# Start-up rescheduling: split query-weight load, key-weight rounding on the scalar engine, later LoRA and FFN weight loads, fewer maxima chunks before the main cycles

A Trainium2 kernel in raw Bass, reviewed for correctness before it was run.

## The reference

~~~python
import numpy as np
import jax
import jax.numpy as jnp
def _softmax(x, axis=-1):
    return jax.nn.softmax(x, axis=axis)
def _gelu(x):
    return jax.nn.gelu(x, approximate=True)
def _silu(x):
    return jax.nn.silu(x)
def _sigmoid(x):
    return jax.nn.sigmoid(x)
def _layernorm(x, axis=-1, eps=1e-05):
    m = jnp.mean(x, axis=axis, keepdims=True)
    v = jnp.var(x, axis=axis, keepdims=True)
    return (x - m) / jnp.sqrt(v + eps)
def _scatter_add(tgt, idx, src, axis=0):
    return tgt.at[idx].add(src)
def _segment_sum(src, seg, n):
    return jax.ops.segment_sum(src, seg, n)
kernel_name = 'mk_seq_postln_d1_jaxref_r8_7c0e26'
def setup_inputs(seed: int=0):
    np.random.seed(seed)
    _w = jnp.asarray
    def _L0_attn_setup():
        import jax, jax.numpy as jnp
        import numpy as np
        B, T, D = (1, 256, 512)
        H, G = (32, 8)
        HD = D // H
        REP = H // G
        KV_DIM = 2 * HD * G
        key = jax.random.key(seed)
        k0, k1, k2, k3 = jax.random.split(key, 4)
        x = jax.random.normal(k0, (B, T, D), dtype=jnp.float32)
        Wq = jax.random.normal(k1, (D, D), dtype=jnp.float32) * 0.02
        Wkv = jax.random.normal(k2, (D, KV_DIM), dtype=jnp.float32) * 0.02
        Wo = jax.random.normal(k3, (D, D), dtype=jnp.float32) * 0.02
        bo = jnp.zeros((D,), dtype=jnp.float32)
        return {'x': x, 'Wq': Wq, 'Wkv': Wkv, 'Wo': Wo, 'bo': bo}
    _L0_attn_in = _L0_attn_setup()
    def _L0_ffn_setup():
        import jax, jax.numpy as jnp
        import numpy as np
        B_, S, D_IN, D_OUT = (4, 256, 512, 512)
        N, RANK, ALPHA = (8, 16, 32)
        SCALE = ALPHA / RANK
        key = jax.random.key(seed)
        kx, ka, kb, kw, kbias = jax.random.split(key, 5)
        x = jax.random.normal(kx, (B_, S, D_IN), dtype=jnp.float32)
        lora_A = jax.random.normal(ka, (N, RANK, D_IN), dtype=jnp.float32) * (1.0 / np.sqrt(D_IN))
        lora_B = jax.random.normal(kb, (N, D_OUT, RANK), dtype=jnp.float32) * (1.0 / np.sqrt(RANK))
        W = jax.random.normal(kw, (D_OUT, D_IN), dtype=jnp.float32) * (1.0 / np.sqrt(D_IN))
        bias = jax.random.normal(kbias, (D_OUT,), dtype=jnp.float32) * 0.01
        lora_weights = jnp.full((N,), 1.0 / N, dtype=jnp.float32)
        return {'x': x, 'lora_A': lora_A, 'lora_B': lora_B, 'W': W, 'bias': bias, 'lora_weights': lora_weights}
    _L0_ffn_in = _L0_ffn_setup()
    _d = {'L0_attn_x': _L0_attn_in['x'], 'L0_attn_Wq': _L0_attn_in['Wq'], 'L0_attn_Wkv': _L0_attn_in['Wkv'], 'L0_attn_Wo': _L0_attn_in['Wo'], 'L0_attn_bo': _L0_attn_in['bo'], 'L0_ffn_lora_A': _L0_ffn_in['lora_A'], 'L0_ffn_lora_B': _L0_ffn_in['lora_B'], 'L0_ffn_W': _L0_ffn_in['W'], 'L0_ffn_bias': _L0_ffn_in['bias'], 'L0_ffn_lora_weights': _L0_ffn_in['lora_weights']}
    _x0 = _d['L0_attn_x']
    _d['L0_attn_x'] = jax.random.normal(jax.random.fold_in(jax.random.key(seed), 1), (1, 1024, 512), dtype=_x0.dtype)
    del _x0
    return _d
def reference(L0_attn_x, L0_attn_Wq, L0_attn_Wkv, L0_attn_Wo, L0_attn_bo, L0_ffn_lora_A, L0_ffn_lora_B, L0_ffn_W, L0_ffn_bias, L0_ffn_lora_weights):
    def _L0_attn_ref(x, Wq, Wkv, Wo, bo):
        import jax, jax.numpy as jnp
        import numpy as np
        B, T, D = (1, 256, 512)
        H, G = (32, 8)
        HD = D // H
        REP = H // G
        KV_DIM = 2 * HD * G
        b, t, d = x.shape
        q = jnp.dot(x, Wq).reshape(b, t, H, HD).transpose(0, 2, 1, 3)
        kv = jnp.dot(x, Wkv).reshape(b, t, G, 2, HD).transpose(2, 3, 0, 1, 4)
        k, v = (kv[:, 0], kv[:, 1])
        k = jnp.broadcast_to(k[:, :, None], (G, b, REP, t, HD)).reshape(b, H, t, HD)
        v = jnp.broadcast_to(v[:, :, None], (G, b, REP, t, HD)).reshape(b, H, t, HD)
        scores = jnp.einsum('bhqd,bhkd->bhqk', q, k)
        causal = jnp.triu(jnp.ones((t, t), dtype=bool), 1)
        scores = jnp.where(causal[None, None], -jnp.inf, scores)
        weights = jax.nn.softmax(scores * (1.0 / HD ** 0.5), axis=-1)
        ctx = jnp.einsum('bhqk,bhkd->bhqd', weights, v)
        ctx = ctx.transpose(0, 2, 1, 3).reshape(b, t, d)
        return jnp.dot(ctx, Wo) + bo
    def _L0_ffn_ref(x, lora_A, lora_B, W, bias, lora_weights):
        import jax, jax.numpy as jnp
        import numpy as np
        B_, S, D_IN, D_OUT = (4, 256, 512, 512)
        N, RANK, ALPHA = (8, 16, 32)
        SCALE = ALPHA / RANK
        h = jnp.einsum('bsd,nrd->nbsr', x, lora_A)
        coef = (SCALE * lora_weights)[:, None, None]
        lora_out = jnp.einsum('nbsr,nor->bso', h, lora_B * coef)
        base = jnp.einsum('bsd,od->bso', x, W) + bias
        return base + lora_out
    x = L0_attn_x
    x = _layernorm(x + _L0_attn_ref(x, L0_attn_Wq, L0_attn_Wkv, L0_attn_Wo, L0_attn_bo), axis=-1)
    x = _layernorm(x + _L0_ffn_ref(x, L0_ffn_lora_A, L0_ffn_lora_B, L0_ffn_W, L0_ffn_bias, L0_ffn_lora_weights), axis=-1)
    return x
_drawn_inputs = setup_inputs
def setup_inputs(seed=0):
    import zlib
    import numpy as np
    out = dict(_drawn_inputs(seed))
    spreads = {'L0_attn_bo': (0.0, 0.1), 'L0_ffn_lora_weights': (0.125, 0.2)}
    factors = {'L0_attn_Wq': 8.0, 'L0_attn_Wkv': 3.362, 'L0_attn_Wo': 3.759, 'L0_ffn_bias': 8.0}
    for name, (base, spread) in spreads.items():
        noise = np.random.default_rng([zlib.crc32(name.encode()), seed]).standard_normal(out[name].shape)
        drawn = base * np.exp(spread * noise) if base else spread * noise
        out[name] = jnp.asarray(drawn.astype(out[name].dtype))
    for name, factor in factors.items():
        out[name] = (out[name] * factor).astype(out[name].dtype)
    return out
~~~

## The kernel before

This version passed the check below.

Parts that the change does not touch are left out, as marked.

~~~python
import numpy as np
import concourse.bass as bass
from concourse import mybir
from contextlib import ExitStack
F32 = mybir.dt.float32
F32R = mybir.dt.float32r
BF16 = mybir.dt.bfloat16
ACT = mybir.ActivationFunctionType
ALU = mybir.AluOpType
AX = mybir.AxisListType.X
P = 128
LOWEST = -3.0e38
EPS = 1e-5
ONE_ONE = float(np.array([0x3F803F80], np.uint32).view(np.float32)[0])
ALPHA = 32
def postln_kernel(nc, x, wq, wkv, wo, bo, lora_a, lora_b, w, bias, lora_w, out):
    _, T, D = x.shape
    N_LORA, RANK, _ = lora_a.shape
    HD = 16
    H = D // HD
    G = wkv.shape[1] // (2 * HD)
    REP = H // G
    NC = D // P
    NT = T // P
    HT = T // 2
    TB = HT // P
    KD = G * HD
    HC = P // HD
    SCALE = 1.0 / HD ** 0.5
    LORA_SCALE = ALPHA / RANK
    assert KD == P and N_LORA * RANK == P and D == HT == 512 and REP == 4 and NC == TB == 4
    NPART = 3
    ROWS = 6 * HD
    NROW = ROWS + NPART
    NU = 2 * G
    CYCLES = [(u, kb) for u in range(NU) for kb in range(TB * (1 + u // G))]
    FIRST = [CYCLES.index((u, 0)) for u in range(NU)]
    NCYC = len(CYCLES)
    LEAD = 3
    SLOTS = 5
    NP_BUF = 3
# ... lines 42 to 48 left out
    CHUNKS = []
# ... lines 50 to 54 left out
    UNIT_CHUNKS = [sum(1 for ch in CHUNKS if ch[0] < u) for u in range(NU + 1)]
# ... lines 56 to 60 left out
    COST = [0]
# ... lines 62 to 65 left out
    ROWS_AT = {rows_cycle(u): u for u in range(1, NU)}
    def score_width(cyc):
        u, kb = CYCLES[cyc]
        return HT - max(0, kb - TB * half_of(u)) * P
    SCORE_BANKS = [0]
    for c in range(NCYC):
        SCORE_BANKS.append(SCORE_BANKS[-1] + len(heads_in_banks(score_width(c))))
    PLAN_A = [(("xT", 0, c), 0) for c in range(NC)]
    PLAN_A += [(("K", 0, 0), 0), (("Q", 0, 0), 0), (("V", 0, 0), 0), (("Q", 0, 1), 0), (("VT", 0, 0), 0)]
    PLAN_A += [(("xT", 1, c), 0) for c in range(NC)]
    PLAN_A += [(("Q", 0, 2), 5), (("K", 1, 0), 11), (("V", 1, 0), 15), (("Q", 0, 3), 20), (("VT", 1, 0), 22)]
    JOBS = [job for job, _ in PLAN_A]
    NJOB_A = len(JOBS)
    ROWS0_AFTER = 15
    LATER = [("Q", 1, c) for c in range(NC)] + [("bT", 0, 0)] + [("WE", 0, c) for c in range(NC)]
    JOBS += LATER
    JOB = {job: n for n, job in enumerate(JOBS)}
    RING = 4
    BLOCK_CYCLES = 2 * 2 * TB
    BY_ACT = ("V", "VT")
    PROJ = [j for j in JOBS if j[0] in ("K", "Q")]
    PROJ_A = sum(1 for j in JOBS[:NJOB_A] if j in PROJ)
# ... lines 88 to 93 left out
    DVE_KINDS = ("xT", "K", "Q", "bT", "WE")
    HIGH_KINDS = ("xT", "K", "Q", "WE")
    STEPS = [(kind, b, 0) for b in range(TB) for kind in ("T1a", "T1b", "T2", "WO", "T3", "FF")]
    FILL = dict(zip((3, 7, 11, 15, 18, 19, 23, 27, 30), LATER))
# ... lines 98 to 103 left out
    POOL_AT = {c + 1: [("low", PROJ.index(job))] for c, job in FILL.items() if job in PROJ}
    for b in range(TB):
        POOL_AT.setdefault(4 * b + 9, []).append(("x", b))
        POOL_AT.setdefault(4 * b + 19, []).append(("wo", b))
        POOL_AT.setdefault(FIRST[G] + b, []).append(("x", TB + b))
        c = [c for c, job in FILL.items() if job == ("WO", b, 0)][0] + 2
        while (c - FIRST[G]) % (2 * TB) not in (0, 1, 2):
            c += 1
        POOL_AT.setdefault(c, []).append(("bias", b))
    WO_HIGH_AT = [4 * c + 17 for c in range(NC)]
    PE_FILL = {"T1a": 520, "T1b": 520, "T2": 520, "T3": 520, "bT": 520, "WE": 1700}
    DVE_FILL = {"T1a": 700, "T1b": 700, "T2": 600, "T3": 600, "bT": 600, "WE": 600, "Q": 950, "WO": 1850, "FF": 1850}
    def pe_time(c):
        kind = FILL[c][0] if c in FILL else None
        return REP * score_width(c) * (1 + 1.1) / 2.4 + (PE_FILL.get(kind, 2600) if kind else 0)
    def dve_time(c):
        return DVE_FILL[FILL[c - 1][0]] if c - 1 in FILL else 0
    def level(chunks, cycles):
        total = COST[chunks[-1] + 1] - COST[chunks[0]]
# ... lines 123 to 126 left out
            low, high = (low, ratio) if sum(room) > total else (ratio, high)
        done, due = 0.0, []
        for r in room:
            done += r
            due.append(sum(1 for n in chunks if COST[n + 1] - COST[chunks[0]] <= done + 1))
        due[-1] = len(chunks)
        return [chunks[0] + d for d in due]
    START_UNITS = 2
    TURN = FIRST[G] - LEAD
    DUE = [UNIT_CHUNKS[START_UNITS]]
    DUE += level(range(UNIT_CHUNKS[START_UNITS], UNIT_CHUNKS[G + 1]), range(TURN))
    for u in range(G + 1, NU):
        DUE += level(range(UNIT_CHUNKS[u], UNIT_CHUNKS[u + 1]), range(FIRST[u - 1] - LEAD, FIRST[u] - LEAD))
    DUE += [len(CHUNKS)] * (NCYC + 1 - len(DUE))
    for u in range(1, NU):
        for c in range(rows_cycle(u), NCYC):
            DUE[c] = max(DUE[c], UNIT_CHUNKS[u + 1])
    def chunks_of_cycle(c):
        lot = range(DUE[c], DUE[c + 1])
        return [lot[len(lot) * q // 4:len(lot) * (q + 1) // 4] for q in range(4)]
    MAX_BANKS, ST_BANKS = 3, 3
    PV_BANK, MISC = 6, 7
# ... lines 149 to 181 left out
    LONG = ("Q", "WO", "FF")
    CHUNK_BANK, CHUNK_BEHIND, MISC_BANK, MISC_BEHIND = place_banks()
    B0 = TB
    TAIL = [("T1", 0), ("T1", 1), ("T2", 0), ("T2", 1), ("T1", 2), ("WO", 0), ("T1", 3), ("T2", 2), ("WO", 1),
            ("T2", 3), ("WO", 2), ("T3", 0), ("WO", 3), ("T3", 1), ("FF", 0), ("T3", 2), ("FF", 1), ("T3", 3),
            ("FF", 2), ("FF", 3)]
    TAIL_ACT = [("T2", 0), ("T2", 1), ("T2", 2), ("N1", 0), ("T2", 3), ("N1", 1), ("T3", 0), ("N1", 2), ("T3", 1),
                ("N1", 3), ("T3", 2), ("N2", 0), ("T3", 3), ("N2", 1), ("N2", 2), ("N2", 3)]
    TAIL_POOL = [("root", 0), ("bias", 0), ("root", 1), ("bias", 1), ("root", 2), ("root", 3), ("root", 0),
# ... lines 191 to 194 left out
    with ctx:
        def sb(name, shape, dt=F32):
            return ctx.enter_context(nc.sbuf_tensor(name, shape, dt))
        def sem(name):
            return ctx.enter_context(nc.semaphore(name))
        WIDE = SCORE_BANKS[rows_cycle(NU - 1) + 1]
        X = sb("X", [P, NT, D])
        RAW = sb("RAW", [P, NU, HT])
# ... lines 203 to 205 left out
        XT = sb("XT", [P, 2, NC, T], F32R)
        WE = XT[:, 0, :, 0:D]
        WEL = XT[:, 1, :, 0:D]
        CT = XT[:, :, :, D:D + 2 * P].rearrange("p a c (b t) -> p b a c t", b=2)
        X1T = XT[:, :, :, D + 2 * P:D + 4 * P].rearrange("p a c (b t) -> p b a c t", b=2)
        WQ = sb("WQ", [P, 2, NC, D + 2 * KD], F32R)
        QS = sb("QS", [P, SLOTS, REP, HT], BF16)
        KS = sb("KS", [P, G, T], BF16)
        VX = sb("VX", [P, NT, G, 2 * HD])
        PB = sb("PB", [P, NP_BUF, REP, HT])
# ... lines 216 to 220 left out
        Z = sb("Z", [P, HT], BF16)
        scrap = sb("scrap", [P, 2, HT], BF16)
        coef = sb("coef", [P, N_LORA])
        MX = sb("MX", [P, 2, TB, REP, 2])
        NM = sb("NM", [P, 2, TB, REP])
        NM2 = sb("NM2", [P, 2, TB, REP])
        NMP = sb("NMP", [P, 2, TB, NPART, REP], BF16)
        NMR = sb("NMR", [P, 2, HT], BF16)
# ... lines 229 to 234 left out
        TC = sb("TC", [P, 9, D])
        CTX = [TC[:, 0, :], TC[:, 1, :]]
        X1 = [TC[:, 2, :], TC[:, 3, :]]
        X1B = [TC[:, 4, :], TC[:, 5, :]]
        OUT = [TC[:, 6, :], TC[:, 7, :]]
# ... lines 240 to 250 left out
        NORM = {job: n for n, job in enumerate(norm_order)}
        PS = ctx.enter_context(nc.psum_tensor("PS", [P, 8, 512], F32))
        scr_q = nc.dram_tensor("scr_q", (2, NC, NPART, P, HT), BF16).ap()
        scr_k = nc.dram_tensor("scr_k", (2, NPART, KD, HT), BF16).ap()
        zeros = sem("zeros")
        x_in = [[sem(f"x_in{h}{c}") for c in range(NC)] for h in range(2)]
        wkv_in, wq_in, ab_in, w_in, wo_in, bo_in = (sem(n) for n in (
            "wkv_in", "wq_in", "ab_in", "w_in", "wo_in", "bo_in"))
        consts = sem("consts")
        job_done = sem("job_done")
        job_freed = sem("job_freed")
        v_read = sem("v_read")
        act_copied = sem("act_copied")
        wk_split = sem("wk_split")
        wv_high, wv_split = sem("wv_high"), sem("wv_split")
        wq_high, wq_split = sem("wq_high"), sem("wq_split")
        b_scaled = sem("b_scaled")
        wo_high, wo_split = sem("wo_high"), sem("wo_split")
        rest_split = sem("rest_split")
        parts_ready = sem("parts_ready")
        parts_out = [sem(f"parts_out{b}") for b in range(2)]
        ks_first = sem("ks_first")
        ks_in = [sem(f"ks_in{h}") for h in range(2)]
        qs_in = [sem(f"qs_in{s}") for s in range(SLOTS)]
# ... lines 275 to 309 left out
        MISC_ORDER = [("rows", 0, 0)] + [FILL[c] if c in FILL else ("rows", ROWS_AT[c], 0)
                                         for c in range(NCYC) if c in FILL or c in ROWS_AT]
        FREED_BY_JOB = set(MISC_ORDER)
# ... lines 313 to 317 left out
            return wq_raw[:, :, k * P:(k + 1) * P].rearrange("p c (j d) -> p c d j", d=HD)
        x_v = x.rearrange("a (h b p) d -> (a h) p b d", h=2, p=P)
        out_v = out.rearrange("a (b p) d -> (a b) p d", p=P)
        block = ctx.enter_context(nc.Block())
        @block.sync
        def _(sp):
            for c in range(NC):
                sp.dma_start(X[:, 0:TB, c * P:(c + 1) * P], x_v[0][:, :, c * P:(c + 1) * P]).then_inc(x_in[0][c], 16)
            sp.dma_start(wkv_raw, wkv.rearrange("(c p) n -> p c n", p=P)).then_inc(wkv_in, 16)
            sp.dma_start(wq_raw, wq.rearrange("(c p) n -> p c n", p=P)).then_inc(wq_in, 16)
            for c in range(NC):
                sp.dma_start(X[:, TB:NT, c * P:(c + 1) * P], x_v[1][:, :, c * P:(c + 1) * P]).then_inc(x_in[1][c], 16)
            sp.dma_start(bo_bc, bo.partition_broadcast(P)).then_inc(bo_in, 16)
            sp.dma_start(bias_bc[:, :], bias.partition_broadcast(P)).then_inc(bo_in, 16)
            def parts_to_dram(n):
                kind, h, c = PROJ[n]
                sp.wait_ge(parts_ready, n + 1)
                dst = scr_k[h] if kind == "K" else scr_q[h, c]
                sp.dma_start(dst.rearrange("a p t -> p a t"), parts[:, n % 2, :, :])\
                    .then_inc(parts_out[n % 2], 16)
            def parts_landed(n):
                sp.wait_ge(parts_out[n % 2], 16 * (n // 2 + 1))
            def load_keys(h, groups, landed):
                parts_landed(PROJ.index(("K", h, 0)))
                src = scr_k[h].rearrange("a (d g) t -> a d g t", g=G)[:, :, groups, :]
                for k, a in enumerate((0, 0, 0, 1, 1, 2)):
                    sp.dma_start(KS[k * HD:(k + 1) * HD, groups, h * HT:(h + 1) * HT], src[a]).then_inc(landed, 16)
            def load_queries(u):
                h, g = divmod(u, G)
                slot = u % SLOTS
                c, j0 = divmod(g * REP, HC)
                if u >= SLOTS:
                    sp.wait_ge(scores, SCORE_BANKS[FIRST[u - SLOTS + 1]])
                parts_landed(PROJ.index(("Q", h, c)))
                row = 0
# ... lines 353 to 357 left out
            def move_maxima(u):
                sp.wait_ge(nm_rows, u + 1)
                for a in range(NPART):
                    sp.dma_start(QS[ROWS + a:ROWS + a + 1, u % SLOTS, :, :], NMR[a * REP:(a + 1) * REP, u % 2, :])\
                        .then_inc(nm_in, 16)
            def store(b):
                sp.wait_ge(out_ready, b + 1)
                sp.dma_start(out_v[b], OUT[b % 2]).then_inc(out_done[b % 2], 16)
            for n in range(PROJ_A):
                if JOB[PROJ[n]] == ROWS0_AFTER + 1:
                    move_maxima(0)
                parts_to_dram(n)
                if n == 1:
                    load_keys(0, slice(0, 2), ks_first)
                    load_queries(0)
                    load_queries(1)
                    load_keys(0, slice(2, G), ks_in[0])
                if n == 2:
                    sp.dma_start(wo_raw, wo.rearrange("(c p) n -> p c n", p=P)).then_inc(wo_in, 16)
                    sp.wait_ge(wq_split, NC)
                    sp.dma_start(w_raw, w.rearrange("(c p) n -> p c n", p=P)).then_inc(w_in, 16)
                    sp.dma_start(a_raw, lora_a.rearrange("n r d -> (n r) d")).then_inc(ab_in, 16)
                    for c in range(NC):
                        sp.dma_start(b_raw[:, c, :, :], lora_b[:, c * P:(c + 1) * P, :]
                                     .rearrange("n p r -> p n r")).then_inc(ab_in, 16)
                    sp.dma_start(coef[:, :], lora_w.partition_broadcast(P)).then_inc(ab_in, 16)
                if n == 3:
                    load_queries(2)
                    load_queries(3)
                if n == 4:
                    load_queries(4)
            load_keys(1, slice(0, G), ks_in[1])
            for cyc, (u, kb) in enumerate(CYCLES):
                if kb == 0 and 1 <= u and u + SLOTS - 1 < NU:
                    load_queries(u + SLOTS - 1)
                if FILL.get(cyc) in PROJ:
                    parts_to_dram(PROJ.index(FILL[cyc]))
                if cyc in ROWS_AT:
                    move_maxima(ROWS_AT[cyc])
                if cyc - 1 in FILL and FILL[cyc - 1][0] == "FF":
                    store(FILL[cyc - 1][1])
            for b in range(TB, NT):
                store(b)
            for s in range(2):
                sp.wait_ge(out_done[s], 16 * (NT // 2))
        @block.gpsimd
        def _(pool):
            step = [0]
            def link(ins):
                step[0] += 1
                ins.then_inc(pool_step, 1)
                pool.wait_ge(pool_step, step[0])
            def constant(ins, n):
                ins.then_inc(consts, 1)
                pool.wait_ge(consts, n)
            def low_part(n):
                pool.wait_ge(rest_split, n + 1)
                s = n % 2
                nc.gpsimd.tensor_tensor(parts[:, s, 2, :], rest[:, s, :], parts[:, s, 1, :], ALU.subtract)\
# ... lines 417 to 426 left out
            def wq_low(k):
                pool.wait_ge(wq_high, k + 1)
                nc.gpsimd.tensor_tensor(wq_part(1, k), wq_part_raw(k), wq_part(0, k).bitcast(F32),
                                        ALU.subtract).then_inc(wq_split, 1)
            wq_low(0)
            wq_low(1)
            wq_low(2)
            wq_low(3)
            constant(nc.gpsimd.memset(VX[:, :, :, HD:2 * HD], 1.0), 5)
            constant(nc.gpsimd.memset(KS[ROWS:NROW, :, :].rearrange("p g t -> p (g t)").bitcast(F32), ONE_ONE), 6)
            for n in range(2, PROJ_A):
                low_part(n)
            pool.wait_ge(ab_in, 16 * (NC + 2))
            for c in range(NC):
                nc.gpsimd.tensor_tensor(b_raw[:, c, :, :], b_raw[:, c, :, :],
                                        coef[:, :].unsqueeze(2).broadcast_to([P, N_LORA, RANK]),
                                        ALU.mult).then_inc(b_scaled, 1)
            pool.wait_ge(bo_in, 32)
            def residual_input(b):
                pool.wait_ge(job_done, JOB[("xT", 1, NC - 1)] + 1)
                nc.gpsimd.tensor_tensor(X[:, b, :], X[:, b, :], bo_bc, ALU.add).then_inc(xr_ready, 1)
            def split_wo(c):
                pool.wait_ge(wo_high, c + 1)
                nc.gpsimd.tensor_tensor(WQ[:, 1, c, 0:D], wo_raw[:, c, :], WQ[:, 0, c, 0:D].bitcast(F32),
                                        ALU.subtract).then_inc(wo_split, 1)
            roots = [0]
            def root():
                n = roots[0]
                roots[0] += 1
                pool.wait_ge(ln_var, n + 1)
                s = slice(n % 4, n % 4 + 1)
                link(nc.gpsimd.tensor_scalar(mv[:, n % 4, 1:2], mv[:, n % 4, 1:2], EPS, None, ALU.add))
                link(nc.gpsimd.tensor_tensor(rstd[:, s], mv[:, n % 4, 1:2], minus_half[:, 0:1], ALU.pow))
                nc.gpsimd.tensor_scalar(shift[:, s], mv[:, n % 4, 0:1], rstd[:, s], -1.0, ALU.mult, ALU.mult)                    .then_inc(ln_root, 1)
            def add_bias(b):
                pool.wait_ge(x1_ready, b + 1)
                if b >= 2:
                    pool.wait_ge(y2_read, b - 1)
                nc.gpsimd.tensor_tensor(X1B[b % 2], X1[b % 2], bias_bc[:, :], ALU.add).then_inc(x1b_ready, 1)
            for cyc, (u, kb) in enumerate(CYCLES):
                d = kb - TB * half_of(u)
                if d >= 0:
                    for pair in range(2):
                        pool.wait_ge(probs, SCORE_BANKS[cyc] + -(-(2 * pair + 2) // heads_per_bank(score_width(cyc))))
                        blk = PB[:, cyc % NP_BUF, 2 * pair:2 * pair + 2, d * P:(d + 1) * P]
                        nc.gpsimd.affine_select(out=blk, in_=blk, compare_op=ALU.is_ge, fill=0.0, base=0,
                                                pattern=[[0, 2], [1, P]], channel_multiplier=-1)\
                            .then_inc(masked, 1)
                        if pair == 0 and cyc - 1 in FILL and FILL[cyc - 1][0] in ("WO", "FF"):
                            root()
                elif cyc - 1 in FILL and FILL[cyc - 1][0] in ("WO", "FF"):
                    root()
                for job in POOL_AT.get(cyc, []):
                    {"low": low_part, "x": residual_input, "wo": split_wo, "bias": add_bias}[job[0]](job[1])
            for kind, i in TAIL_POOL:
                if kind == "root":
                    root()
                else:
                    add_bias(B0 + i)
        @block.scalar
        def _(act):
            def act_job(n):
                kind, h, c = JOBS[n]
                if kind == "bT":
                    return
                act.wait_ge(job_done, n + 1)
                if kind == "V":
                    nc.scalar.activation(vT, job_bank(n), ACT.Copy).then_inc(v_read, 1)
                elif kind == "VT":
                    nc.scalar.activation(VX[:, h * TB:(h + 1) * TB, :, 0:HD],
                                         job_bank(n).rearrange("p (b g d) -> p b g d", b=TB, d=HD), ACT.Copy)\
                        .then_inc(v_read, 1)
                elif kind == "xT":
                    half = slice(h * HT, (h + 1) * HT)
                    nc.scalar.activation(XT[:, 0, c, half], job_bank(n), ACT.Copy).then_inc(act_copied, 1)
                elif kind == "WE":
                    nc.scalar.activation(WE[:, c, :], job_bank(n), ACT.Copy).then_inc(act_copied, 1)
                else:
                    m = PROJ.index((kind, h, c))
                    if m >= 2:
                        act.wait_ge(parts_out[m % 2], 16 * (m // 2))
                    nc.scalar.activation(parts[:, m % 2, 0, :], job_bank(n), ACT.Copy).then_inc(act_copied, 1)
            def middle_part(n):
                act.wait_ge(*freed(PROJ[n]))
                nc.scalar.activation(parts[:, n % 2, 1, :], rest[:, n % 2, :], ACT.Copy).then_inc(rest_split, 1)
            def turn_rows(u):
                act.wait_ge(nm_turned, u + 1)
                if u >= 2:
                    act.wait_ge(nm_in, 16 * NPART * (u - 1))
                nc.scalar.activation(NMR[0:NPART * REP, u % 2, :], PS[0:NPART * REP, MISC_BANK["rows", u, 0], :],
                                     ACT.Copy)\
                    .then_inc(nm_rows, 1)
            def evacuate(u):
                last = FIRST[u + 1] if u + 1 < NU else NCYC
                act.wait_ge(pv_done, last)
                if u >= G + 4:
                    act.wait_ge(wo_split, NC)
                nc.scalar.activation(RAW[:, u, :], PS[:, PV_BANK, :], ACT.Copy).then_inc(raw_out, 1)
            def context_high(b, bank):
                act.wait_ge(t2_done, b + 1)
                if b >= 2:
                    act.wait_ge(wo_done, b - 1)
                nc.scalar.activation(CT[:, b % 2, 0, :, :], blocks(PS[:, bank, :]), ACT.Copy).then_inc(ct_hi, 1)
            def x1_high(b, bank):
                act.wait_ge(t3_done, b + 1)
                if b >= 2:
                    act.wait_ge(ffn_done, b - 1)
                nc.scalar.activation(X1T[:, b % 2, 0, :, :], blocks(PS[:, bank, :]), ACT.Copy).then_inc(x1_hi, 1)
            def scaled(result, n, ready):
                s = slice(n % 4, n % 4 + 1)
                act.wait_ge(ln_root, n + 1)
                nc.scalar.activation(result, Y(n), ACT.Identity, bias=shift[:, s], scale=rstd[:, s])                    .then_inc(ready, 1)
            def first_norm(b):
                if b >= 2:
                    act.wait_ge(x1b_ready, b - 1)
                    act.wait_ge(t3_done, b - 1)
                scaled(X1[b % 2], NORM["WO", b], x1_ready)
            def second_norm(b):
                if b >= 2:
                    act.wait_ge(out_done[b % 2], 16 * (b // 2))
                scaled(OUT[b % 2], NORM["FF", b], out_ready)
            def wq_high_half(k):
                act.wait_ge(wq_in, 16)
                nc.scalar.activation(wq_part(0, k), wq_part_raw(k), ACT.Copy).then_inc(wq_high, 1)
            def wo_high_half(c):
                act.wait_ge(wo_in, 16)
                act.wait_ge(job_done, JOB[("Q", 1, NC - 1)] + 1)
                nc.scalar.activation(WQ[:, 0, c, 0:D], wo_raw[:, c, :], ACT.Copy).then_inc(wo_high, 1)
            for n in range(NJOB_A):
                act_job(n)
                if JOBS[n] in PROJ:
                    middle_part(PROJ.index(JOBS[n]))
                if n == NC - 1:
                    act.wait_ge(wkv_in, 16)
                    nc.scalar.activation(WQ[:, 0, :, D + KD:D + 2 * KD].rearrange("p c (g d) -> p c g d", d=HD),
                                         wkv_v[:, :, 1, :, :], ACT.Copy).then_inc(wv_high, 1)
                    wq_high_half(0)
                    wq_high_half(1)
                if n == NC + 1:
                    wq_high_half(2)
                    wq_high_half(3)
                if n == ROWS0_AFTER:
                    turn_rows(0)
            for cyc, (u, kb) in enumerate(CYCLES):
                d = max(0, kb - TB * half_of(u))
                if cyc >= NP_BUF:
                    act.wait_ge(pv_done, cyc - NP_BUF + 1)
                for k, heads in enumerate(heads_in_banks(HT - d * P)):
                    e = SCORE_BANKS[cyc] + k
                    act.wait_ge(scores, e + 1)
                    nc.scalar.activation(PB[:, cyc % NP_BUF, heads[0]:heads[-1] + 1, d * P:HT],
                                         PS[:, score_bank(e), 0:len(heads) * (HT - d * P)]
# ... lines 579 to 611 left out
        def _(dve):
            step = [0]
            def link(ins):
                step[0] += 1
                ins.then_inc(dve_step, 1)
                dve.wait_ge(dve_step, step[0])
            def chunk_max(n):
                u, qb, own, heads = CHUNKS[n]
                j0, j1 = heads[0], heads[-1] + 1
                part = MX[:, u % 2, qb, :, :]
                bank = PS[:, CHUNK_BANK[n], :]
                dve.wait_ge(max_scores, n + 1)
                if not own:
                    nc.vector.tensor_reduce(part[:, j0:j1, 0:1], bank, AX, ALU.max).then_inc(max_read, 1)
                    return
                width = (qb + 1) * P
                bank = bank[:, 0:len(heads) * width].rearrange("p (j t) -> p j t", t=width)
                if n >= 2:
                    dve.wait_ge(max_read, n - 1)
                for j in heads:
                    last = nc.vector.tensor_tensor_reduce(
# ... lines 633 to 638 left out
            def finish_maxima(u):
                par = u % 2
                dve.wait_ge(max_read, UNIT_CHUNKS[u + 1])
                link(nc.vector.tensor_reduce(NM[:, par, :, :], MX[:, par, :, :, :], AX, ALU.max, negate=True))
                if u >= 2:
                    dve.wait_ge(nm_turned, u - 1)
                link(nc.vector.tensor_copy(NMP[:, par, :, 0, :], NM[:, par, :, :]))
                link(nc.vector.tensor_tensor(NM2[:, par, :, :], NM[:, par, :, :], NMP[:, par, :, 0, :],
# ... lines 647 to 650 left out
            def dve_job(n):
# ... lines 652 to 655 left out
                if kind == "bT":
                    dve.wait_ge(job_done, n + 1)
                else:
                    dve.wait_ge(act_copied, nth(JOBS[n], HIGH_KINDS))
                if kind == "xT":
                    half = slice(h * HT, (h + 1) * HT)
                    nc.vector.tensor_tensor(XT[:, 1, c, half], bank, XT[:, 0, c, half].bitcast(F32),
                                            ALU.subtract).then_inc(job_freed, 1)
                elif kind in ("K", "Q"):
# ... lines 665 to 668 left out
                    if m < 2:
                        dve.wait_ge(rest_split, m + 1)
                        dve.wait_ge(*freed(JOBS[n]))
                        nc.vector.tensor_tensor(parts[:, s, 2, :], rest[:, s, :], parts[:, s, 1, :], ALU.subtract)\
                            .then_inc(parts_ready, 1)
                elif kind == "bT":
                    nc.vector.tensor_scalar(bT, bank, LORA_SCALE, None, ALU.mult).then_inc(job_freed, 1)
                elif kind == "WE":
                    nc.vector.tensor_tensor(WEL[:, c, :], bank, WE[:, c, :].bitcast(F32), ALU.subtract)\
                        .then_inc(job_freed, 1)
            def normalise_context(b, k, bank):
                n = 2 * b + k
                dve.wait_ge(t1_done, n + 1)
                heads = PS[:, bank, :].rearrange("p (h e) -> p h e", e=2 * HD)
                if k == 0 and b >= 2:
                    dve.wait_ge(t2_done, b - 1)
                link(nc.vector.reciprocal(rec[:, n % 4, :], heads[:, :, HD]))
                nc.vector.tensor_tensor(CTX[b % 2][:, k * D // 2:(k + 1) * D // 2].rearrange("p (h d) -> p h d", d=HD),
                                        heads[:, :, 0:HD], rec[:, n % 4, :].unsqueeze(2)
                                        .broadcast_to([P, H // 2, HD]), ALU.mult).then_inc(ctx_ready, 1)
            def context_low(b, bank):
                dve.wait_ge(ct_hi, b + 1)
                nc.vector.tensor_tensor(CT[:, b % 2, 1, :, :], blocks(PS[:, bank, :]),
                                        CT[:, b % 2, 0, :, :].bitcast(F32), ALU.subtract).then_inc(ct_ready, 1)
            def x1_low(b, bank):
                dve.wait_ge(x1_hi, b + 1)
                nc.vector.tensor_tensor(X1T[:, b % 2, 1, :, :], blocks(PS[:, bank, :]),
                                        X1T[:, b % 2, 0, :, :].bitcast(F32), ALU.subtract).then_inc(x1t_ready, 1)
            residuals = [0, 0]
            def y_free(n):
                m = n - 1 if n < 2 * TB else n - 4
                if m >= 0 and (n < 2 * TB or m >= 2 * TB):
                    dve.wait_ge(x1_ready, sum(1 for kind, _ in norm_order[:m + 1] if kind == "WO"))
                    dve.wait_ge(out_ready, sum(1 for kind, _ in norm_order[:m + 1] if kind == "FF"))
            def moments(n):
                s = n % 4
                for read, count in zip((y1_read, y2_read), residuals):
                    if count:
                        dve.wait_ge(read, count)
                link(nc.vector.bn_stats(stats[:, s, :], Y(n)))
                nc.vector.bn_aggr(mv[:, s, :], stats[:, s, :]).then_inc(ln_var, 1)
            def first_residual(b, bank):
                n = NORM["WO", b]
                y_free(n)
                dve.wait_ge(wo_done, b + 1)
                dve.wait_ge(xr_ready, b + 1)
                nc.vector.tensor_tensor(Y(n), PS[:, bank, :], X[:, b, :], ALU.add).then_inc(y1_read, 1)
                residuals[0] += 1
            def second_residual(b, bank):
                n = NORM["FF", b]
                y_free(n)
                dve.wait_ge(ffn_done, b + 1)
                dve.wait_ge(x1b_ready, b + 1)
                nc.vector.tensor_tensor(Y(n), PS[:, bank, :], X1B[b % 2], ALU.add).then_inc(y2_read, 1)
                residuals[1] += 1
            nc.vector.memset(Z[:, :], 0.0).then_inc(zeros, 1)
            for n in range(NJOB_A):
                for part in range(3):
                    if part == 2:
                        dve_job(n)
                    for k in chunks_of_job(n, part):
                        if k == 0:
                            dve.wait_ge(consts, 3)
                        chunk_max(k)
                if n == NC - 1:
                    dve.wait_ge(wkv_in, 16)
                    keys = wkv_v[:, :, 0, :, :].rearrange("p c g d -> p c d g")
                    hi, lo = (WQ[:, a, :, D:D + KD].rearrange("p c (d g) -> p c d g", g=G) for a in range(2))
                    link(nc.vector.tensor_copy(hi, keys))
                    nc.vector.tensor_tensor(lo, keys, hi.bitcast(F32), ALU.subtract).then_inc(wk_split, 1)
                    dve.wait_ge(wv_high, 1)
                    hi, lo = (WQ[:, a, :, D + KD:D + 2 * KD].rearrange("p c (g d) -> p c g d", d=HD)
                              for a in range(2))
                    nc.vector.tensor_tensor(lo, wkv_v[:, :, 1, :, :], hi.bitcast(F32), ALU.subtract)\
                        .then_inc(wv_split, 1)
            for cyc in range(NCYC):
                kind, b, _ = job = FILL.get(cyc - 1, ("", 0, 0))
                if kind in ("T1a", "T1b"):
# ... lines 747 to 774 left out
        def _(pe):
# ... lines 776 to 815 left out
            def pe_job(n, part, parts=3):
# ... lines 817 to 830 left out
                elif kind in ("K", "V", "Q"):
                    if part == 0:
                        pe.wait_ge(*{"K": (wk_split, 1), "V": (wv_split, 1), "Q": (wq_split, c + 1)}[kind])
                        pe.wait_ge(*freed(("xT", h, NC - 1)))
                    col = {"K": D, "V": D + KD, "Q": c * P}[kind]
# ... lines 836 to 842 left out
                elif kind == "bT":
                    if part == 0:
                        pe.wait_ge(b_scaled, NC)
                    for cc in share(part, parts, NC):
                        last = nc.tensor.transpose(bank[:, cc * P:(cc + 1) * P],
                                                   b_raw[:, cc, :, :].rearrange("p n r -> p (n r)"), ident[:, :])
                elif kind == "WE":
                    if part == 0:
                        pe.wait_ge(w_in, 16)
                        pe.wait_ge(*freed(("bT", 0, 0)))
                    for k in share(part, parts, 1 + NC):
# ... lines 854 to 861 left out
            def pe_step(kind, b, bank, part, parts=3):
# ... lines 863 to 894 left out
                if part == parts - 1:
                    last.then_inc(done, 1)
            def run_idle(count):
                for _ in range(count):
                    nc.tensor.matmul(PS[:, MISC, :], Z[:, 0:P], Z[:, :], start=True, stop=True)
            pe.wait_ge(zeros, 1)
            run_idle(9)
            pe.wait_ge(consts, 1)
            for n in range(NJOB_A):
                for part in range(3):
                    pe_job(n, part)
                    for k in chunks_of_job(n, part):
                        chunk_scores(k)
                if n == ROWS0_AFTER:
                    turn_maxima(0)
            for job in JOBS[NJOB_A - RING:NJOB_A]:
                pe.wait_ge(*freed(job))
            pe.wait_ge(consts, 6)
            def filler(cyc, head):
                if cyc not in FILL:
                    return
                kind, b, _ = job = FILL[cyc]
                long = kind in LONG
# ... lines 918 to 956 left out
                        pe.wait_ge(probs, e - ST_BANKS + 1)
                last = nc.tensor.matmul(PS[:, score_bank(e), place * width:(place + 1) * width],
                                        KS[0:NROW, u % G, kb * P:(kb + 1) * P],
                                        QS[0:NROW, u % SLOTS, j, d * P:HT], start=True, stop=True)
                if place == heads_per_bank(width) - 1:
                    last.then_inc(scores, 1)
            for cyc, (u, kb) in enumerate(CYCLES):
                if cyc == 0:
                    pe.wait_ge(nm_rows, 1)
                    run_idle(16)
                if kb == 0:
                    pe.wait_ge(nm_in, 16 * NPART * (u + 1))
                for j, lot in enumerate(chunks_of_cycle(cyc)):
                    for n in lot:
                        chunk_scores(n)
                    head_scores(cyc, j)
                    filler(cyc, j)
                if cyc:
                    accumulate(cyc - 1)
# ... lines 976 to 1001 left out
_INS = ["L0_attn_x", "L0_attn_Wq", "L0_attn_Wkv", "L0_attn_Wo", "L0_attn_bo", "L0_ffn_lora_A", "L0_ffn_lora_B",
        "L0_ffn_W", "L0_ffn_bias", "L0_ffn_lora_weights"]
_OUTS = [((1, 1024, 512), "float32")]
def kernel(**inputs):
# ... lines 1006 to 1011 left out
    for name in _INS:
        a = _np.ascontiguousarray(inputs[name])
        arrays[f"in_{name}_dram"] = a
        args.append(nc.dram_tensor(f"in_{name}_dram", a.shape, _mybir.dt.from_np(a.dtype), kind="ExternalInput").ap())
    for i, (shape, dtype) in enumerate(_OUTS):
        dt = _mybir.dt.from_np(_np.dtype(dtype))
        args.append(nc.dram_tensor(f"out_{i}_dram", shape, dt, kind="ExternalOutput").ap())
# ... lines 1019 to 1023 left out
~~~

## The change

The change shortens the phase before the first attention cycle. The query weights arrive in two transfers so that the first 128 columns can be rounded early, and the high half of the key weights is rounded by the scalar engine instead of the vector engine. The LoRA and FFN weight loads and the LoRA scaling move into the main cycles, where there is slack before `bT` at cycle 18. Six maxima chunks of unit 1 move from the projection phase into cycle 0, and the tensor engine's idle matmuls are redistributed to keep its clock up.

~~~diff
--- before.py
+++ after.py
@@ -72,9 +72,9 @@
         SCORE_BANKS.append(SCORE_BANKS[-1] + len(heads_in_banks(score_width(c))))
     PLAN_A = [(("xT", 0, c), 0) for c in range(NC)]
     PLAN_A += [(("K", 0, 0), 0), (("Q", 0, 0), 0), (("V", 0, 0), 0), (("Q", 0, 1), 0), (("VT", 0, 0), 0)]
     PLAN_A += [(("xT", 1, c), 0) for c in range(NC)]
-    PLAN_A += [(("Q", 0, 2), 5), (("K", 1, 0), 11), (("V", 1, 0), 15), (("Q", 0, 3), 20), (("VT", 1, 0), 22)]
+    PLAN_A += [(("Q", 0, 2), 5), (("K", 1, 0), 11), (("V", 1, 0), 13), (("Q", 0, 3), 15), (("VT", 1, 0), 16)]
     JOBS = [job for job, _ in PLAN_A]
     NJOB_A = len(JOBS)
     ROWS0_AFTER = 15
     LATER = [("Q", 1, c) for c in range(NC)] + [("bT", 0, 0)] + [("WE", 0, c) for c in range(NC)]
@@ -109,8 +109,10 @@
         c = [c for c, job in FILL.items() if job == ("WO", b, 0)][0] + 2
         while (c - FIRST[G]) % (2 * TB) not in (0, 1, 2):
             c += 1
         POOL_AT.setdefault(c, []).append(("bias", b))
+    LORA_AT, W_AT, SCALE_AT = (0, 2, 4, 6), 8, 14
+    POOL_AT.setdefault(SCALE_AT, []).append(("lora", 0))
     WO_HIGH_AT = [4 * c + 17 for c in range(NC)]
     PE_FILL = {"T1a": 520, "T1b": 520, "T2": 520, "T3": 520, "bT": 520, "WE": 1700}
     DVE_FILL = {"T1a": 700, "T1b": 700, "T2": 600, "T3": 600, "bT": 600, "WE": 600, "Q": 950, "WO": 1850, "FF": 1850}
     def pe_time(c):
@@ -132,9 +134,9 @@
         due[-1] = len(chunks)
         return [chunks[0] + d for d in due]
     START_UNITS = 2
     TURN = FIRST[G] - LEAD
-    DUE = [UNIT_CHUNKS[START_UNITS]]
+    DUE = [PLAN_A[-1][1]]
     DUE += level(range(UNIT_CHUNKS[START_UNITS], UNIT_CHUNKS[G + 1]), range(TURN))
     for u in range(G + 1, NU):
         DUE += level(range(UNIT_CHUNKS[u], UNIT_CHUNKS[u + 1]), range(FIRST[u - 1] - LEAD, FIRST[u] - LEAD))
     DUE += [len(CHUNKS)] * (NCYC + 1 - len(DUE))
@@ -261,8 +263,9 @@
         job_freed = sem("job_freed")
         v_read = sem("v_read")
         act_copied = sem("act_copied")
         wk_split = sem("wk_split")
+        wk_high = sem("wk_high")
         wv_high, wv_split = sem("wv_high"), sem("wv_split")
         wq_high, wq_split = sem("wq_high"), sem("wq_split")
         b_scaled = sem("b_scaled")
         wo_high, wo_split = sem("wo_high"), sem("wo_split")
@@ -323,9 +326,11 @@
         def _(sp):
             for c in range(NC):
                 sp.dma_start(X[:, 0:TB, c * P:(c + 1) * P], x_v[0][:, :, c * P:(c + 1) * P]).then_inc(x_in[0][c], 16)
             sp.dma_start(wkv_raw, wkv.rearrange("(c p) n -> p c n", p=P)).then_inc(wkv_in, 16)
-            sp.dma_start(wq_raw, wq.rearrange("(c p) n -> p c n", p=P)).then_inc(wq_in, 16)
+            wq_v = wq.rearrange("(c p) n -> p c n", p=P)
+            sp.dma_start(wq_raw[:, :, 0:P], wq_v[:, :, 0:P]).then_inc(wq_in, 16)
+            sp.dma_start(wq_raw[:, :, P:D], wq_v[:, :, P:D]).then_inc(wq_in, 16)
             for c in range(NC):
                 sp.dma_start(X[:, TB:NT, c * P:(c + 1) * P], x_v[1][:, :, c * P:(c + 1) * P]).then_inc(x_in[1][c], 16)
             sp.dma_start(bo_bc, bo.partition_broadcast(P)).then_inc(bo_in, 16)
             sp.dma_start(bias_bc[:, :], bias.partition_broadcast(P)).then_inc(bo_in, 16)
@@ -373,22 +378,24 @@
                     load_queries(1)
                     load_keys(0, slice(2, G), ks_in[0])
                 if n == 2:
                     sp.dma_start(wo_raw, wo.rearrange("(c p) n -> p c n", p=P)).then_inc(wo_in, 16)
-                    sp.wait_ge(wq_split, NC)
-                    sp.dma_start(w_raw, w.rearrange("(c p) n -> p c n", p=P)).then_inc(w_in, 16)
-                    sp.dma_start(a_raw, lora_a.rearrange("n r d -> (n r) d")).then_inc(ab_in, 16)
-                    for c in range(NC):
-                        sp.dma_start(b_raw[:, c, :, :], lora_b[:, c * P:(c + 1) * P, :]
-                                     .rearrange("n p r -> p n r")).then_inc(ab_in, 16)
-                    sp.dma_start(coef[:, :], lora_w.partition_broadcast(P)).then_inc(ab_in, 16)
                 if n == 3:
                     load_queries(2)
                     load_queries(3)
                 if n == 4:
                     load_queries(4)
             load_keys(1, slice(0, G), ks_in[1])
             for cyc, (u, kb) in enumerate(CYCLES):
+                if cyc in LORA_AT:
+                    c = LORA_AT.index(cyc)
+                    sp.dma_start(b_raw[:, c, :, :], lora_b[:, c * P:(c + 1) * P, :]
+                                 .rearrange("n p r -> p n r")).then_inc(ab_in, 16)
+                if cyc == W_AT:
+                    sp.wait_ge(wq_split, NC)
+                    sp.dma_start(coef[:, :], lora_w.partition_broadcast(P)).then_inc(ab_in, 16)
+                    sp.dma_start(a_raw, lora_a.rearrange("n r d -> (n r) d")).then_inc(ab_in, 16)
+                    sp.dma_start(w_raw, w.rearrange("(c p) n -> p c n", p=P)).then_inc(w_in, 16)
                 if kb == 0 and 1 <= u and u + SLOTS - 1 < NU:
                     load_queries(u + SLOTS - 1)
                 if FILL.get(cyc) in PROJ:
                     parts_to_dram(PROJ.index(FILL[cyc]))
@@ -435,14 +442,15 @@
             constant(nc.gpsimd.memset(VX[:, :, :, HD:2 * HD], 1.0), 5)
             constant(nc.gpsimd.memset(KS[ROWS:NROW, :, :].rearrange("p g t -> p (g t)").bitcast(F32), ONE_ONE), 6)
             for n in range(2, PROJ_A):
                 low_part(n)
-            pool.wait_ge(ab_in, 16 * (NC + 2))
-            for c in range(NC):
-                nc.gpsimd.tensor_tensor(b_raw[:, c, :, :], b_raw[:, c, :, :],
-                                        coef[:, :].unsqueeze(2).broadcast_to([P, N_LORA, RANK]),
-                                        ALU.mult).then_inc(b_scaled, 1)
             pool.wait_ge(bo_in, 32)
+            def scale_lora(_):
+                pool.wait_ge(ab_in, 16 * (NC + 2))
+                for c in range(NC):
+                    nc.gpsimd.tensor_tensor(b_raw[:, c, :, :], b_raw[:, c, :, :],
+                                            coef[:, :].unsqueeze(2).broadcast_to([P, N_LORA, RANK]),
+                                            ALU.mult).then_inc(b_scaled, 1)
             def residual_input(b):
                 pool.wait_ge(job_done, JOB[("xT", 1, NC - 1)] + 1)
                 nc.gpsimd.tensor_tensor(X[:, b, :], X[:, b, :], bo_bc, ALU.add).then_inc(xr_ready, 1)
             def split_wo(c):
@@ -476,9 +484,9 @@
                             root()
                 elif cyc - 1 in FILL and FILL[cyc - 1][0] in ("WO", "FF"):
                     root()
                 for job in POOL_AT.get(cyc, []):
-                    {"low": low_part, "x": residual_input, "wo": split_wo, "bias": add_bias}[job[0]](job[1])
+                    {"low": low_part, "lora": scale_lora, "x": residual_input, "wo": split_wo, "bias": add_bias}[job[0]](job[1])
             for kind, i in TAIL_POOL:
                 if kind == "root":
                     root()
                 else:
@@ -545,9 +553,9 @@
                 if b >= 2:
                     act.wait_ge(out_done[b % 2], 16 * (b // 2))
                 scaled(OUT[b % 2], NORM["FF", b], out_ready)
             def wq_high_half(k):
-                act.wait_ge(wq_in, 16)
+                act.wait_ge(wq_in, 16 if k == 0 else 32)
                 nc.scalar.activation(wq_part(0, k), wq_part_raw(k), ACT.Copy).then_inc(wq_high, 1)
             def wo_high_half(c):
                 act.wait_ge(wo_in, 16)
                 act.wait_ge(job_done, JOB[("Q", 1, NC - 1)] + 1)
@@ -557,8 +565,11 @@
                 if JOBS[n] in PROJ:
                     middle_part(PROJ.index(JOBS[n]))
                 if n == NC - 1:
                     act.wait_ge(wkv_in, 16)
+                    nc.scalar.activation(WQ[:, 0, :, D:D + KD].rearrange("p c (d g) -> p c d g", g=G),
+                                         wkv_v[:, :, 0, :, :].rearrange("p c g d -> p c d g"), ACT.Copy)\
+                        .then_inc(wk_high, 1)
                     nc.scalar.activation(WQ[:, 0, :, D + KD:D + 2 * KD].rearrange("p c (g d) -> p c g d", d=HD),
                                          wkv_v[:, :, 1, :, :], ACT.Copy).then_inc(wv_high, 1)
                     wq_high_half(0)
                     wq_high_half(1)
@@ -733,9 +744,9 @@
                 if n == NC - 1:
                     dve.wait_ge(wkv_in, 16)
                     keys = wkv_v[:, :, 0, :, :].rearrange("p c g d -> p c d g")
                     hi, lo = (WQ[:, a, :, D:D + KD].rearrange("p c (d g) -> p c d g", g=G) for a in range(2))
-                    link(nc.vector.tensor_copy(hi, keys))
+                    dve.wait_ge(wk_high, 1)
                     nc.vector.tensor_tensor(lo, keys, hi.bitcast(F32), ALU.subtract).then_inc(wk_split, 1)
                     dve.wait_ge(wv_high, 1)
                     hi, lo = (WQ[:, a, :, D + KD:D + 2 * KD].rearrange("p c (g d) -> p c g d", d=HD)
                               for a in range(2))
@@ -904,8 +915,10 @@
                 for part in range(3):
                     pe_job(n, part)
                     for k in chunks_of_job(n, part):
                         chunk_scores(k)
+                if n == NC - 1:
+                    run_idle(8)
                 if n == ROWS0_AFTER:
                     turn_maxima(0)
             for job in JOBS[NJOB_A - RING:NJOB_A]:
                 pe.wait_ge(*freed(job))
@@ -962,9 +975,9 @@
                     last.then_inc(scores, 1)
             for cyc, (u, kb) in enumerate(CYCLES):
                 if cyc == 0:
                     pe.wait_ge(nm_rows, 1)
-                    run_idle(16)
+                    run_idle(6)
                 if kb == 0:
                     pe.wait_ge(nm_in, 16 * NPART * (u + 1))
                 for j, lot in enumerate(chunks_of_cycle(cyc)):
                     for n in lot:
~~~

## The check

The check is the build for the chip, then a run in the instruction-level simulator with its race detector on. The run must end, and the outputs must be finite and agree with the reference within bounds. The ways it can end:

A. it passes
B. a data race: two accesses to the same memory (SBUF, PSUM or DRAM) that nothing orders, a PSUM bank conflict among them
C. a semaphore race: a wait that different increments can meet, or an increment or clear that is not ordered with a wait and can change what the wait sees
D. deadlock or hang: instructions wait on each other for ever, whether the build finds the cycle, the simulator stops, or the run times out
E. NaN or inf turns up in an output or on the way
F. wrong values: finite, but they differ from the reference by more than the check allows
G. a read of memory that was never written or still holds another tile's data, or an access out of bounds
H. the build refuses the kernel: no space, an operand or instruction that the hardware rules do not allow, or a check of the builder such as low-precision accumulation
I. the chip stops the program with an error

## The review, before the run

**Query weights, least trusted.** `wq_raw` is now filled by two transfers issued back to back from SP. They are `wq_raw[:, :, 0:P]` and `wq_raw[:, :, P:D]`, and both end in `.then_inc(wq_in, 16)`. No wait stands between them. ACT then uses `act.wait_ge(wq_in, 16 if k == 0 else 32)`.

The wait for 32 is sound because it needs every increment of both transfers. The wait for 16 is not. The Trainium skill's "DMA: Bandwidth & Descriptors" says that a transfer's 16 increments come one by one from up to 16 independent engines. It also says that two transfers in flight on one semaphore can fill each other's count.

Both transfers span 128 partitions, so each uses 16 engines. Fifteen increments from the first and one from the second already make 16, with one engine's share of columns 0:128 still missing. `wq_high_half(0)` would then read stale `wq_raw`. `wq_low(0)` inherits the same gap, since it is ordered only through `wq_high`. Issue order on SP does not order completions.

The rest of the kernel avoids this pattern:
- `x_in` has one semaphore for each of eight loads.
- `ks_first` is separate from `ks_in[0]`.
- `parts_out`, `out_done` and `qs_in` are split by parity or slot.
- `bo_in` and `ab_in` are waited for only at their full totals, 32 and 96.
- `nm_in` is shared, but the next unit's maxima are moved only after PE has passed the previous wait.

The wait at 16 is the only visible one that two unordered transfers can meet.

**Key weights.** ACT writes the high half and increments `wk_high`. DVE waits for `wk_high` 1, subtracts and increments `wk_split`, and PE's K job waits for that. PE is thus ordered after both halves. ACT at job 3 needs only `job_done` and `wkv_in`, so no cycle arises. The permuted view matches the one DVE used, and `wq_part` already gives ACT such views. Safe.

**LoRA and FFN loads.** `ab_in` receives four `b_raw` loads, `coef` and `a_raw`, which is 6 × 16 = 96, and the wait is `16 * (NC + 2)` = 96. SP reaches cycle 8 needing Pool only up to `low_part` at POOL_AT 4 and 8. Pool waits at cycle 14, PE needs `b_scaled` at cycle 18, and WE starts at 19. No deadlock.

The `b_raw` loads now precede `sp.wait_ge(wq_split, NC)`. By then SP has passed `parts_ready` 6. That count descends from job Q03, whose PE work waits for `wq_split` 4. Any reuse of raw-weight space is therefore still ordered. `a_raw` and `w_raw` keep the explicit wait. The new live ranges of `b_raw`, `a_raw` and `w_raw` lie inside the old ones.

**Chunk schedule.** A first-half unit has 1+2+4+4 = 11 chunks. Phase A now ends at 16 and `DUE[0]` is 16. `level` still starts at 22, so cycle 0 takes chunks 16 to 21 plus its own share, and none is skipped. Unit 0 still completes by job 14, ahead of `ROWS0_AFTER` = 15. Unit 1 completes in cycle 0. With `LEAD` = 3 its rows are turned at cycle 4 − 3 = 1, which is in time. The bank placement is not shown; it should follow `DUE`.

**Idle matmuls.** `run_idle(8)` after job 3 writes bank `MISC` = 7. With three maxima banks and a ring of four, the jobs most naturally take banks 3 to 6, and no chunk has started. It would be unsafe only if the hidden job ring included bank 7. The reduced run at cycle 0 still follows `nm_rows` 1.

**Numerics.** The key high half is rounded to the same dtype, and its low half is the exact remainder of that value. No accuracy change of note.

A 20%, B 11%, C 60%, D 3%, E 1%, F 2%, G 1%, H 2%, I 0%

Forecast: C

## The result

The version failed with a semaphore race.

~~~text
SemaphoreRace: Activation (I-738) waits for semaphore $110 wq_in >= 16, which can be met by SP (I-57) (incremented it to 16) and also by SP (I-58) (incremented it to 32): on hardware the wait may pass after either.
~~~

## The repair

A later version passed the same check. Against the failing version:

~~~diff
--- before.py
+++ after.py
@@ -252,18 +252,19 @@
         norm_order += [(kind, B0 + i) for kind, i in TAIL if kind in ("WO", "FF")]
         NORM = {job: n for n, job in enumerate(norm_order)}
         PS = ctx.enter_context(nc.psum_tensor("PS", [P, 8, 512], F32))
         scr_q = nc.dram_tensor("scr_q", (2, NC, NPART, P, HT), BF16).ap()
         scr_k = nc.dram_tensor("scr_k", (2, NPART, KD, HT), BF16).ap()
         zeros = sem("zeros")
         x_in = [[sem(f"x_in{h}{c}") for c in range(NC)] for h in range(2)]
         wkv_in, wq_in, ab_in, w_in, wo_in, bo_in = (sem(n) for n in (
             "wkv_in", "wq_in", "ab_in", "w_in", "wo_in", "bo_in"))
+        wq_rest_in = sem("wq_rest_in")
         consts = sem("consts")
         job_done = sem("job_done")
         job_freed = sem("job_freed")
         v_read = sem("v_read")
         act_copied = sem("act_copied")
         wk_split = sem("wk_split")
         wk_high = sem("wk_high")
         wv_high, wv_split = sem("wv_high"), sem("wv_split")
         wq_high, wq_split = sem("wq_high"), sem("wq_split")
@@ -323,19 +324,19 @@
         out_v = out.rearrange("a (b p) d -> (a b) p d", p=P)
         block = ctx.enter_context(nc.Block())
         @block.sync
         def _(sp):
             for c in range(NC):
                 sp.dma_start(X[:, 0:TB, c * P:(c + 1) * P], x_v[0][:, :, c * P:(c + 1) * P]).then_inc(x_in[0][c], 16)
             sp.dma_start(wkv_raw, wkv.rearrange("(c p) n -> p c n", p=P)).then_inc(wkv_in, 16)
             wq_v = wq.rearrange("(c p) n -> p c n", p=P)
             sp.dma_start(wq_raw[:, :, 0:P], wq_v[:, :, 0:P]).then_inc(wq_in, 16)
-            sp.dma_start(wq_raw[:, :, P:D], wq_v[:, :, P:D]).then_inc(wq_in, 16)
+            sp.dma_start(wq_raw[:, :, P:D], wq_v[:, :, P:D]).then_inc(wq_rest_in, 16)
             for c in range(NC):
                 sp.dma_start(X[:, TB:NT, c * P:(c + 1) * P], x_v[1][:, :, c * P:(c + 1) * P]).then_inc(x_in[1][c], 16)
             sp.dma_start(bo_bc, bo.partition_broadcast(P)).then_inc(bo_in, 16)
             sp.dma_start(bias_bc[:, :], bias.partition_broadcast(P)).then_inc(bo_in, 16)
             def parts_to_dram(n):
                 kind, h, c = PROJ[n]
                 sp.wait_ge(parts_ready, n + 1)
                 dst = scr_k[h] if kind == "K" else scr_q[h, c]
                 sp.dma_start(dst.rearrange("a p t -> p a t"), parts[:, n % 2, :, :])\
@@ -548,19 +549,19 @@
                 if b >= 2:
                     act.wait_ge(x1b_ready, b - 1)
                     act.wait_ge(t3_done, b - 1)
                 scaled(X1[b % 2], NORM["WO", b], x1_ready)
             def second_norm(b):
                 if b >= 2:
                     act.wait_ge(out_done[b % 2], 16 * (b // 2))
                 scaled(OUT[b % 2], NORM["FF", b], out_ready)
             def wq_high_half(k):
-                act.wait_ge(wq_in, 16 if k == 0 else 32)
+                act.wait_ge(wq_rest_in if k else wq_in, 16)
                 nc.scalar.activation(wq_part(0, k), wq_part_raw(k), ACT.Copy).then_inc(wq_high, 1)
             def wo_high_half(c):
                 act.wait_ge(wo_in, 16)
                 act.wait_ge(job_done, JOB[("Q", 1, NC - 1)] + 1)
                 nc.scalar.activation(WQ[:, 0, c, 0:D], wo_raw[:, c, :], ACT.Copy).then_inc(wo_high, 1)
             for n in range(NJOB_A):
                 act_job(n)
                 if JOBS[n] in PROJ:
                     middle_part(PROJ.index(JOBS[n]))
~~~

## Which parts matter

Each of these was run through the same check:

- only the part of the repair at lines 261 to 261 (from `consts = sem("consts")`) of the failing version: failed with a semaphore race, as before
- the repair without its part at lines 332 to 332 (from `sp.dma_start(wq_raw[:, :, P:D], wq_v[:, :, P:D]).then_inc(wq_in, 16)`) of the failing version: failed with a semaphore race, as before
- the repair without its part at lines 557 to 557 (from `act.wait_ge(wq_in, 16 if k == 0 else 32)`) of the failing version: deadlocked ("DeadlockException: Deadlock detected! / simulate(): machine quiescent with 19 timeline(s) still parked — deadlock: /   core 0 I-1723: parked on SemWait { wait: SyncWait { sync_type: semaphore, id: 120, ant_name: Some("act_copied"), wait_mode: sem_ge_imm, wait_value: Some(5), wait_reg: None }, receive_overhead_ns: 7 }")

## Why

The change splits the load of `wq_raw` in two. Both transfers leave SP one after the other and both raise one semaphore:

- `sp.dma_start(wq_raw[:, :, 0:P], wq_v[:, :, 0:P]).then_inc(wq_in, 16)`
- `sp.dma_start(wq_raw[:, :, P:D], wq_v[:, :, P:D]).then_inc(wq_in, 16)`

ACT then waits with `act.wait_ge(wq_in, 16 if k == 0 else 32)`. Only `wq_high_half(0)` waits for 16, so that is the wait the tool calls I-738. I-57 and I-58 are the two transfers, since the message has them bring `wq_in` to 16 and to 32.

Before the change one transfer gave 16, and 16 was the semaphore's whole total. After it the total is 32, and 16 is only a midpoint. Nothing makes SP wait for the first transfer before it issues the second, so both can be in flight together. A count of 16 does not name the first transfer. It can be 15 increments of the first and one of the second, with one engine's share of columns 0:128 still to land. The checker reports this as a wait that "can be met by" either increment.

What the early wait guards is real data. `wq_part_raw(0)` is a view of `wq_raw[:, :, 0:P]`, which ACT rounds into the high half. Pool's `wq_low(0)` reads the same raw columns and is ordered only through `wq_high`.

The repair gives each transfer its own semaphore. The rest now raises `wq_rest_in`, and ACT uses `act.wait_ge(wq_rest_in if k else wq_in, 16)`. For either semaphore 16 is now the full total of one transfer, so the wait means that all of that transfer has landed. This is a cure and not a way to quiet the check: the early start of k = 0 stays, and the ordering it needs now exists.

The runs of parts separate the lines:

- The declaration of `wq_rest_in` alone changes nothing, as expected of a name.
- Without the changed transfer line, both transfers still raise `wq_in`, and the same class of failure returns. The new wait alone is no help.
- Without the changed wait line, `wq_in` stops at 16 while `wq_high_half(1)` still asks for 32, and the kernel deadlocks.

The printed line of that deadlock fits. ACT reaches `wq_high_half(1)` at the end of trip n = 3, after the four `xT` copies have brought `act_copied` to 4. The fifth increment is the copy of the K job in trip n = 4, which ACT never reaches. A wait for `act_copied` 5, such as the one in `dve_job` for that K job, therefore parks for good. ACT's own parked wait is not in the printed text.

The other parts of the change have nothing to do with the failure. The repair leaves them all in place and passes: the key rounding on ACT, the later LoRA and FFN loads, the new chunk counts and the idle matmuls.

No message above concerns the wait at 32 on the shared semaphore. The passing versions wait for `bo_in` at 32, the full total of its two transfers, which suggests that the checker accepts a wait of that kind. Two other repairs look possible: waiting for 32 at k = 0 too, which gives up the early start, or making SP wait between the transfers. Both are not run.

## On a chip

Yes, it could do harm. The Trainium skill's "DMA: Bandwidth & Descriptors" says that a transfer's 16 increments come from engines that finish independently, and that two transfers in flight on one semaphore were observed on trn2 to let a wait pass over stale data. Here ACT could round stale columns of `wq_raw` into the query weights without any error; no chip run of this kernel is shown.

## The review in hindsight

The review forecast C and named the very wait the tool reports. The deciding step was to treat the 16 as a partial count of a 32 total: "Fifteen increments from the first and one from the second already make 16". It did not take issue order on SP as completion order.

It also compared the new wait with the kernel's other semaphores. `bo_in` and `ab_in` also collect several transfers, but in the code shown each is waited for only at its full total, which is why they do not fall under the same complaint.

Apart from the wait for 32, the places it called safe stayed unchanged in the repaired version, which passed. One remark was made without showing its grounds: for `nm_in` the review states that later moves follow PE's earlier wait without quoting the chain of waits. No run above contradicts it.

## What to carry to other kernels

When one load is split so that its first piece can be used early, check every wait on its semaphore against the new total. A wait below the total of transfers that may be in flight together does not say which of them has landed, even if one engine issued them in order. Give each separately awaited piece its own semaphore, and change the increment and the wait together: here the new wait without the new increment still raced, and the new increment without the new wait deadlocked.
